# A change to a kernel

A Trainium2 kernel in raw Bass. Each change is traced through the code before it is run; then its result is given, and at the end why.

## The inputs

The reference program's inputs, by name, type and shape:

~~~text
L0_attn_a_x: float32 [16, 512, 256]
L0_attn_a_ln_gamma: float32 [256]
L0_attn_a_ln_beta: float32 [256]
L0_attn_a_Wq: float32 [256, 256]
L0_attn_a_bq: float32 [256]
L0_attn_a_Wk: float32 [256, 256]
L0_attn_a_bk: float32 [256]
L0_attn_a_Wv: float32 [256, 256]
L0_attn_a_bv: float32 [256]
L0_attn_a_Wo: float32 [256, 256]
L0_attn_a_bo: float32 [256]
L0_attn_b_Wq: float32 [256, 256]
L0_attn_b_bq: float32 [256]
L0_attn_b_Wk: float32 [256, 256]
L0_attn_b_bk: float32 [256]
L0_attn_b_Wv: float32 [256, 256]
L0_attn_b_bv: float32 [256]
L0_attn_b_Wo: float32 [256, 256]
L0_attn_b_bo: float32 [256]
L0_attn_b_pos_bias: float32 [16, 1023]
L0_ffn_w_gate: float32 [704, 256]
L0_ffn_w_up: float32 [704, 256]
L0_ffn_w_down: float32 [256, 704]
~~~

## The kernel

This version passes the check below. Parts that the changes do not touch are left out, as marked.

~~~python
import concourse.bass as bass
from concourse import mybir
from contextlib import ExitStack
FP32 = mybir.dt.float32
BF16 = mybir.dt.bfloat16
ALU = mybir.AluOpType
ACT = mybir.ActivationFunctionType
AX = mybir.AxisListType
P = 128
B, L, D = 16, 512, 256
H = 16
DH = D // H
NT = L // P
DT = D // P
HT = H // DT
G = 4
# ... lines 17 to 23 stand in the diff
K_PARTS = (0, 1, 0, 1, 2, 0)
# ... lines 25 to 31 stand in the diff
F = 704
BLK = 16
FT = (F + P - 1) // P
HALF = F // 2
NTOK = B * L // P
NGU = 2 * F // P
ROUND = float(2 ** 22)
UNTIE = 1.0 - 2.0 ** -23
def at(index, per, n):
    return index * per + n
# ... lines 42 to 44 left out
def prepare_weights(nc, w_gate, w_up, w_down, wgu_t, wd_t, ident):
    sems = []
    with ExitStack() as ctx:
        ctx.callback(release, nc, sems)
        def sb(name, shape, dt=FP32):
            return ctx.enter_context(nc.sbuf_tensor(name, shape, dt))
        def sem(name):
            sems.append(nc.alloc_semaphore(name))
            return sems[-1]
        wide = max(NGU * D, DT * FT * P)
        w = [sb("w_gu", [P, NGU * D]), sb("w_dn", [P, DT * FT * P])]
        norm = sb("w_norm", [P, NGU * D])
# ... lines 57 to 59 left out
        amax, scale, inverse = (sb(f"w_{n}", [P, nblk]) for n in ("amax", "scale", "inverse"))
        tp = [ctx.enter_context(nc.psum_tensor(f"w_tp{i}", [P, 4, P], FP32)) for i in range(2)]
        loaded = [sem("w_gu_loaded"), sem("w_dn_loaded")]
        ident_set = sem("ident_set")
        normed = sem("w_normed")
# ... lines 65 to 105 left out
        def _(dve):
# ... lines 107 to 111 left out
            for i, n in enumerate((NGU * D, DT * FT * P)):
# ... lines 113 to 129 left out
                dve.tensor_tensor(wv, nv, spread(scale), ALU.mult).then_inc(quantised, 1)
                dve.wait_ge(quantised, i + 1)
        @block.tensor
        def _(pe):
            pe.wait_ge(ident_set, 2)
            n = 0
            for i, part in enumerate((jobs, jobs_dn)):
                pe.wait_ge(quantised, i + 1)
                for src, _ in part:
                    if n >= 2:
                        pe.wait_ge(copied, n - 1)
                    pe.transpose(tp[n % 2][:, 0, :], src, ident[:, :]).then_inc(transposed, 1)
                    n += 1
def attention(nc, name, rotary, x_src, x_dst, scratch, ident, w, vecs, tables):
    sems = []
    with ExitStack() as ctx:
        ctx.callback(release, nc, sems)
        def sb(n, shape, dt=FP32):
            return ctx.enter_context(nc.sbuf_tensor(f"{name}_{n}", shape, dt))
        def sem(n):
            sems.append(nc.alloc_semaphore(f"{name}_{n}"))
            return sems[-1]
        def ps(n, shape):
            return ctx.enter_context(nc.psum_tensor(f"{name}_{n}", shape, FP32))
        norms = 2 if rotary else 1
        heads_in_table = 1 if rotary else H
        weight = {k: sb(f"w_{k}", [P, DT, D]) for k in w}
        vec = {k: sb(f"v_{k}", [P, DT]) for k in vecs}
        bv_row, bo_row = sb("bv_row", [P, D]), sb("bo_row", [P, D])
        table = sb("table", [P, heads_in_table, TAB])
# ... lines 160 to 166 stand in the diff
        rope_c, rope_s = (sb("rope_c", [P, L]), sb("rope_s", [P, L])) if rotary else (None, None)
        qk, rest = sb("qk", [P, L]), sb("rest", [P, L])
        parts = sb("parts", [P, 2, NPART, L], BF16)
# ... lines 170 to 186 stand in the diff
        set_up = sem("set_up")
        flipped, flip_copied = sem("flipped"), sem("flip_copied")
        x_loaded, x_stored = sem("x_loaded"), sem("x_stored")
        stats_done, aggr_done = sem("stats_done"), sem("aggr_done")
        eps_added, rstd_done = sem("eps_added"), sem("rstd_done")
        normed = sem("normed")
        zt_done, zt_copied = sem("zt_done"), sem("zt_copied")
        proj_done, roped = sem("proj_done"), sem("roped")
        qk_ready = sem("qk_ready")
# ... lines 196 to 221 stand in the diff
                      (bo_row[:, :], tables["bo"].unsqueeze(0).to_broadcast([P, D]))]
            if rotary:
                loads += [(cos[:, :], tables["cos"]), (sin[:, :], tables["sin"])]
# ... lines 225 to 232 stand in the diff
                sp.wait_ge(lo_done, at(p, NI, i + 1))
                sp.dma_start(scratch[i].rearrange("a p n -> p a n"), parts[:, i % 2, :, :])\
                    .then_inc(parts_saved[i % 2], 16)
            def load_stacks(p, t):
                for saved in parts_saved:
                    sp.wait_ge(saved, at(p, 16 * NI // 2, 16 * t + 16))
                for stack, order, i in ((q_stack[t], Q_PARTS, 2 * t), (k_stack[t], K_PARTS, 2 * t + 1)):
                    for slot, part in enumerate(order):
                        sp.dma_start(stack[DH * slot:DH * (slot + 1), :, :],
                                     scratch[i][part].rearrange("(h d) n -> d h n", d=DH))\
# ... lines 243 to 257 stand in the diff
                    save_item(b + 1, 1)
                    sp.wait_ge(scored, at(b, STEPS, STEPS // 2))
                    sp.sem_inc(dma_gate, 1)
                    load_stacks(b + 1, 0)
# ... lines 262 to 277 stand in the diff
            pool.memset(eps4[:, :], LN_EPS).then_inc(set_up, 1)
            pool.memset(power4[:, :], -0.5).then_inc(set_up, 1)
            pool.memset(values[:, :, :, :], 0.0).then_inc(set_up, 1)
            pool.wait_ge(set_up, 3)
            pool.memset(values[:, :, :, DH:DH + 1], 1.0).then_inc(set_up, 1)
            if rotary:
                pool.memset(table[:, :, :], 0.0).then_inc(set_up, 1)
                pool.wait_ge(set_up, 5)
                pool.affine_select(out=table[:, 0, :], in_=table[:, 0, :], compare_op=ALU.is_ge, fill=MASKED,
                                   base=L - P, pattern=[[-1, TAB]], channel_multiplier=1).then_inc(set_up, 1)
            else:
                pool.memset(flip[:, :], 0.0).then_inc(set_up, 1)
                pool.wait_ge(set_up, 5)
# ... lines 291 to 297 stand in the diff
                pool.wait_ge(eps_added, at(p, norms, k + 1))
                pool.tensor_tensor(rstd[:, k, :], var_eps[:, k, :], power4[:, :], ALU.pow).then_inc(rstd_done, 1)
            def rotate(p, i):
                pool.wait_ge(roped, at(p, 2 * NI, 2 * i + 2))
# ... lines 302 to 335 stand in the diff
                dve.wait_ge(stats_done, at(p, norms, k + 1))
                dve.sem_inc(gate, 1)
                for t in range(NT):
                    ins = dve.bn_aggr(mv[:, k, t, :], stats[:, k, t, :])
# ... lines 340 to 359 stand in the diff
                if i:
                    dve.wait_ge(qk_ready, at(p, NI, i))
# ... lines 362 to 405 stand in the diff
                dve.tensor_tensor(heads_out[:, qt, g * G * DH:(g + 1) * G * DH].rearrange("p (j d) -> p j d", j=G),
                                  turned_o[:, :, 0:DH],
                                  denom[:, v % 2, :].unsqueeze(2).to_broadcast([P, G, DH]), ALU.mult)\
                    .then_inc(unit_done, 1)
# ... lines 410 to 515 stand in the diff
                    act.wait_ge(flipped, n + 1)
# ... lines 517 to 649 stand in the diff
                        pe.wait_ge(flip_copied, n - 1)
                    pe.matmul(s_ps[n % 2][:, 0:TAB // 2], flip[:, :],
# ... lines 652 to 686 stand in the diff
        ctx.callback(release, nc, sems)
        def sb(n, shape, dt=FP32):
            return ctx.enter_context(nc.sbuf_tensor(f"{name}_{n}", shape, dt))
        def sem(n):
            sems.append(nc.alloc_semaphore(f"{name}_{n}"))
            return sems[-1]
        def ps(n, shape):
            return ctx.enter_context(nc.psum_tensor(f"{name}_{n}", shape, FP32))
        XB, HB = 2 * D // BLK, F // BLK
        x_in, x_res, x_out = sb("x_in", [P, 2, D]), sb("x_res", [P, 2, D]), sb("x_out", [P, 2, D])
# ... lines 697 to 726 left out
        gate, dma_gate = sem("gate"), sem("dma_gate")
# ... lines 728 to 807 left out
        def _(dve):
            def z_norm_stats(i):
                dve.wait_ge(x_loaded, 16 * i + 16)
                for c in range(2):
                    ins = dve.bn_stats(stats[:, c, :], x_in[:, c, :])
# ... lines 813 to 815 left out
                for c in range(2):
                    ins = dve.bn_aggr(mv[:, c, :], stats[:, c, :])
# ... lines 818 to 951 left out
            def turn_z(i, first=False):
                if not first:
                    pe.wait_ge(z_copied, i)
                pe.wait_ge(z_ready, i + 1)
                for c in range(2):
                    for j in range(DT):
                        ins = pe.transpose(zt_ps[:, c, j, :], z_dq[:, c * D + j * P:c * D + (j + 1) * P], ident[:, :])
                ins.then_inc(z_turned, 1)
# ... lines 960 to 1005 left out
        ident = ctx.enter_context(nc.sbuf_tensor("ident", [P, P], FP32))
# ... lines 1007 to 1054 left out
~~~

## The check

Each version is built for the chip and then run in the instruction-level simulator with its race detector on. The run must end, and the outputs must be finite and agree with the reference within bounds. A version can fail by a data race, a semaphore race, a deadlock, NaN or inf, wrong values, a read of memory that it has not written, or a refusal by the build. The simulator fills memory that was never written with NaN and refuses most reads of bytes that still belong to an earlier tile. The race detector takes semaphore waits and drains, with what follows from them, as order. Queue order serves between TensorE's matmuls and transposes, except in the row-tile case below; on another engine it does not order a compute instruction's write after an earlier compute instruction's read, whatever the distance. It also counts as data races, when nothing orders them, two engines on one PSUM bank and 32-partition quadrant, reads included; two matmuls from different row tiles of one tiling mode into one bank and quadrant; and two Pool instructions in which different Q7 cores both read or both write the same 16 partitions, the cores being counted from each operand's start partition. A wait on an engine's compute instruction covers its earlier compute instructions. Most reads of SBUF or PSUM bytes last written under another tensor's name are refused, padding included.

## Change 1, to the kernel above

~~~diff
--- before.py
+++ after.py
@@ -17,7 +17,6 @@
 VW = 32
 UNITS = (H // G) * NT
 STEPS = UNITS * G
-PAIRS = STEPS // 2
 TAB = L + L - P
 NPART = 3
 Q_PARTS = (0, 0, 1, 1, 0, 2)
@@ -25,7 +24,18 @@
 SLOTS = len(Q_PARTS)
 KROWS = SLOTS * DH
 LOADS = 16 * 2 * SLOTS
-ITEM0, ITEM_GAP = 19, 10
+RING = 4
+LAG = 4
+O_FIRST = 9
+O_LAST = O_FIRST + NT - 1
+O_TURN = O_LAST + 2
+V_SLOT = (0, 4)
+Z_SLOT = (8, 28)
+HEADS_SLOT = (12, 16)
+OUT_SLOT = (20, 24)
+ITEM_SLOT = (32, 40, 48, 56)
+TAIL = OUT_SLOT[1] + 2
+ACT_EVERY = {True: 0, False: 4}
 LN_EPS = 1e-5
 SCALE = 0.25
 MASKED = -4e9
@@ -160,7 +170,7 @@
         cos, sin = (sb("cos", [P, L]), sb("sin", [P, L])) if rotary else (None, None)
         flip = None if rotary else sb("flip", [P, P])
         eps4, power4 = sb("eps4", [P, NT]), sb("power4", [P, NT])
-        x_in, y, z = sb("x_in", [P, NT, D]), sb("y", [P, NT, D]), sb("z", [P, NT, D])
+        x_in, y, z = sb("x_in", [P, NT, D]), sb("y", [P, NT, D]) if rotary else None, sb("z", [P, NT, D])
         stats, mv = sb("stats", [P, norms, NT, 6]), sb("mv", [P, norms, NT, 2])
         var_eps, rstd = sb("var_eps", [P, norms, NT]), sb("rstd", [P, norms, NT])
         zt = sb("zt", [P, DT, L])
@@ -170,17 +180,18 @@
         q_stack = [sb(f"q_stack{t}", [KROWS, HT, L], BF16) for t in range(DT)]
         k_stack = [sb(f"k_stack{t}", [KROWS, HT, L], BF16) for t in range(DT)]
         values = sb("values", [P, NT, H, VW])
-        biased = sb("biased", [P, 2, L])
-        top = sb("top", [P, 4])
-        shifted = sb("shifted", [P, 4, L])
+        late_values = sb("late_values", [P, NT, G, DH])
+        biased = sb("biased", [P, RING, L])
+        top = sb("top", [P, RING])
+        shifted = sb("shifted", [P, RING, L])
         probs = sb("probs", [P, 2, G, NT, P])
         o_sb = sb("o_sb", [P, P])
         denom = sb("denom", [P, 2, G])
         heads_out = sb("heads_out", [P, NT, D])
         heads_t = sb("heads_t", [P, DT, L])
-        x_res, res_sum, x_out = sb("x_res", [P, NT, D]), sb("res_sum", [P, NT, D]), sb("x_out", [P, NT, D])
-        s_ps = [ps(f"s_ps{i}", [P, L]) for i in range(2)]
-        t_ps = [ps(f"t_ps{i}", [P, 2, L]) for i in range(2)]
+        x_res, res_next, x_out = (sb(n, [P, NT, D]) for n in ("x_res", "res_next", "x_out"))
+        s_ps = [ps(f"s_ps{i}", [P, L]) for i in range(RING)]
+        t_ps = [ps(f"t_ps{i}", [P, L]) for i in range(2)]
         o_ps = ps("o_ps", [P, L])
         misc = ps("misc", [P, L])
         const_loaded = sem("const_loaded")
@@ -196,26 +207,49 @@
         hi_done, rest_done, mid_done, lo_done = (sem(n) for n in ("hi_done", "rest_done", "mid_done", "lo_done"))
         parts_saved = [sem(f"parts_saved{i}") for i in range(2)]
         stack_loaded = [sem(f"stack_loaded{t}") for t in range(DT)]
-        v_proj, v_ready = sem("v_proj"), sem("v_ready")
-        scored, biased_done, shift_done = sem("scored"), sem("biased_done"), sem("shift_done")
+        v_proj, v_ready, late_ready = sem("v_proj"), sem("v_ready"), sem("late_ready")
+        scored, biased_done = sem("scored"), sem("biased_done")
+        dve_shifted, act_shifted = sem("dve_shifted"), sem("act_shifted")
         turned, probs_ready, pv_done = sem("turned"), sem("probs_ready"), sem("pv_done")
         o_copied, o_turned = sem("o_copied"), sem("o_turned")
         denom_done, unit_done = sem("denom_done"), sem("unit_done")
         ht_done, ht_copied = sem("ht_done"), sem("ht_copied")
         out_proj, out_added = sem("out_proj"), sem("out_added")
-        res_summed, res_done = sem("res_summed"), sem("res_done")
-        gate, dma_gate = sem("gate"), sem("dma_gate")
+        res_taken, res_done = sem("res_taken"), sem("res_done")
+        gate, dma_gate, pool_gate = sem("gate"), sem("dma_gate"), sem("pool_gate")
         block = ctx.enter_context(nc.Block())
         x_src_v = x_src.rearrange("b (t p) d -> b p t d", p=P)
         x_dst_v = x_dst.rearrange("b (t p) d -> b p t d", p=P)
         uses = 2 if rotary else 1
+        HI = 5 if rotary else 1
         items = [("q", 0), ("k", 0), ("q", 1), ("k", 1)]
         NI = len(items)
+        n_const = 16 * (len(w) + len(vecs) + (4 if rotary else 3))
         def width(u):
             return P * (u % NT + 1) if rotary else L
+        def on_act(n):
+            return ACT_EVERY[rotary] and n % ACT_EVERY[rotary] == ACT_EVERY[rotary] - 1
+        def shifts(b, n):
+            every = ACT_EVERY[rotary]
+            if not every:
+                return at(b, STEPS, n), 0
+            return at(b, STEPS - STEPS // every, n - n // every), at(b, STEPS // every, n // every)
+        def since(eng, sem, value):
+            if not isinstance(value, int) or value > 0:
+                eng.wait_ge(sem, value)
+        class Body:
+            def __init__(self, first=False, prep=True, tail=False):
+                self.first, self.prep, self.tail = first, prep, tail
+            def runs(self, n):
+                return (not self.first) if n < 0 else not self.tail
+        def bodies(eng, body):
+            body(0, Body(first=True))
+            with eng.Fori(1, B - 1) as b:
+                body(b, Body())
+            body(B - 1, Body(prep=False))
+            body(B, Body(prep=False, tail=True))
         @block.sync
         def _(sp):
-            n_const = 0
             loads = [(weight[k][:, :, :], w[k].rearrange("(t p) n -> p t n", p=P)) for k in w]
             loads += [(vec[k][:, :], vecs[k]) for k in vecs]
             loads += [(bv_row[:, :], tables["bv"].unsqueeze(0).to_broadcast([P, D])),
@@ -225,8 +259,6 @@
             else:
                 src = tables["bias"]
                 loads += [(table[:, :, :], bass.AP(src.tensor, 0, [[1, P], [src.shape[1], H], [1, TAB]]))]
-            for dst, src in loads:
-                sp.dma_start(dst, src).then_inc(const_loaded, 16)
             def load_x(b):
                 sp.dma_start(x_in[:, :, :], x_src_v[b, :, :, :]).then_inc(x_loaded, 16)
             def save_item(p, i):
@@ -243,15 +275,30 @@
                             .then_inc(stack_loaded[t], 16)
             sp.sem_inc(x_stored, 16)
             load_x(0)
+            for dst, src in loads:
+                sp.dma_start(dst, src).then_inc(const_loaded, 16)
             for t in range(DT):
                 save_item(0, 2 * t)
                 save_item(0, 2 * t + 1)
                 load_stacks(0, t)
-            def body(b, last):
-                if not last:
-                    sp.wait_ge(res_done, b + 1)
+            def body(b, kind):
+                if kind.prep:
+                    sp.wait_ge(res_taken, b + 1)
                     sp.sem_inc(dma_gate, 1)
                     load_x(b + 1)
+                if kind.runs(0) and not kind.first:
+                    sp.wait_ge(stack_loaded[1], at(b, LOADS, 0))
+                    sp.sem_inc(dma_gate, 1)
+                    save_item(b, 3)
+                    sp.sem_inc(dma_gate, 1)
+                    sp.wait_ge(scored, at(b, STEPS, 0))
+                    sp.sem_inc(dma_gate, 1)
+                    load_stacks(b, 1)
+                if not kind.first:
+                    sp.wait_ge(out_added, at(b, 2, 0))
+                    sp.sem_inc(dma_gate, 1)
+                    sp.dma_start(x_dst_v[b - 1, :, :, :], x_out[:, :, :]).then_inc(x_stored, 16)
+                if kind.prep:
                     sp.wait_ge(stack_loaded[0], at(b, LOADS, LOADS))
                     sp.sem_inc(dma_gate, 1)
                     save_item(b + 1, 0)
@@ -262,16 +309,7 @@
                     sp.wait_ge(stack_loaded[1], at(b, LOADS, LOADS))
                     sp.sem_inc(dma_gate, 1)
                     save_item(b + 1, 2)
-                    save_item(b + 1, 3)
-                    sp.wait_ge(scored, at(b, STEPS, STEPS))
-                    sp.sem_inc(dma_gate, 1)
-                    load_stacks(b + 1, 1)
-                sp.wait_ge(out_added, at(b, 2, 2))
-                sp.sem_inc(dma_gate, 1)
-                sp.dma_start(x_dst_v[b, :, :, :], x_out[:, :, :]).then_inc(x_stored, 16)
-            with sp.Fori(0, B - 1) as b:
-                body(b, False)
-            body(B - 1, True)
+            bodies(sp, body)
             sp.wait_ge(x_stored, 16 * B + 16)
         @block.gpsimd
         def _(pool):
@@ -291,7 +329,8 @@
                 pool.affine_select(out=flip[:, :], in_=flip[:, :], compare_op=ALU.not_equal, fill=1.0,
                                    base=1 - P, pattern=[[1, P]], channel_multiplier=1).then_inc(set_up, 1)
             pool.wait_ge(set_up, 6)
-            pool.wait_ge(const_loaded, 16 * (len(w) + len(vecs) + (4 if rotary else 3)))
+            pool.wait_ge(const_loaded, n_const)
+            bo = bo_row[:, :].unsqueeze(1).to_broadcast([P, NT, D])
             def norm_scale(p, k):
                 pool.wait_ge(aggr_done, at(p, norms, k + 1))
                 pool.tensor_tensor(var_eps[:, k, :], mv[:, k, :, 1], eps4[:, :], ALU.add).then_inc(eps_added, 1)
@@ -302,34 +341,40 @@
                 if i:
                     pool.wait_ge(rest_done, at(p, NI, i))
                 pool.tensor_tensor(qk[:, :], rope_c[:, :], rope_s[:, :], ALU.add).then_inc(qk_ready, 1)
-            def residual(p, first):
-                bo = bo_row[:, :].unsqueeze(1).to_broadcast([P, NT, D])
-                if not first:
-                    pool.wait_ge(out_added, at(p - 1, 2, 2))
+            def take_residual(p):
                 pool.wait_ge(normed, at(p, norms, norms))
+                since(pool, res_done, p)
+                other = y[:, :, :] if rotary else bo
+                pool.tensor_tensor(res_next[:, :, :], x_in[:, :, :], other, ALU.add).then_inc(res_taken, 1)
+            def residual(b):
+                pool.wait_ge(res_taken, b + 1)
+                since(pool, out_added, at(b, 2, 0))
                 if rotary:
-                    pool.tensor_tensor(res_sum[:, :, :], x_in[:, :, :], y[:, :, :], ALU.add).then_inc(res_summed, 1)
-                    pool.wait_ge(res_summed, p + 1)
-                    pool.tensor_tensor(x_res[:, :, :], res_sum[:, :, :], bo, ALU.add).then_inc(res_done, 1)
+                    pool.tensor_tensor(x_res[:, :, :], res_next[:, :, :], bo, ALU.add).then_inc(res_done, 1)
                 else:
-                    pool.tensor_tensor(x_res[:, :, :], x_in[:, :, :], bo, ALU.add).then_inc(res_done, 1)
-            def prepare(p, first):
-                for k in range(norms):
-                    norm_scale(p, k)
-                if rotary:
-                    for i in range(NI):
-                        rotate(p, i)
-                residual(p, first)
-            prepare(0, True)
-            with pool.Fori(1, B) as p:
-                prepare(p, False)
+                    pool.sem_inc(pool_gate, 1)
+                    pool.tensor_copy(x_res[:, :, :], res_next[:, :, :]).then_inc(res_done, 1)
+            for k in range(norms):
+                norm_scale(0, k)
+            take_residual(0)
+            for i in range(NI if rotary else 0):
+                rotate(0, i)
+            def body(b, kind):
+                if kind.prep:
+                    for k in range(norms):
+                        norm_scale(b + 1, k)
+                if kind.runs(0):
+                    residual(b)
+                if kind.prep:
+                    take_residual(b + 1)
+                    for i in range(NI if rotary else 0):
+                        rotate(b + 1, i)
+            bodies(pool, body)
         @block.vector
         def _(dve):
-            def norm(p, k, source, out, first):
+            def norm(p, k, source):
                 if k == 0:
                     dve.wait_ge(x_loaded, at(p, 16, 16))
-                    if not first:
-                        dve.wait_ge(res_done, p)
                 for t in range(NT):
                     ins = dve.bn_stats(stats[:, k, t, :], source[:, t, :])
                 ins.then_inc(stats_done, 1)
@@ -340,20 +385,16 @@
                 ins.then_inc(aggr_done, 1)
             def norm_apply(p, k, source, out):
                 dve.wait_ge(rstd_done, at(p, norms, k + 1))
+                since(dve, res_taken, p)
                 for t in range(NT):
                     ins = dve.tensor_scalar(out[:, t, :], source[:, t, :], mv[:, k, t, 0:1], rstd[:, k, t:t + 1],
                                             ALU.subtract, ALU.mult)
                 ins.then_inc(normed, 1)
-            def norm_first(p, first=False):
-                norm(p, 0, x_in, y, first)
             def norm_second(p):
                 norm_apply(p, 0, x_in, y if rotary else z)
                 if rotary:
                     dve.wait_ge(normed, at(p, norms, 1))
-                    norm(p, 1, y, z, True)
-            def norm_third(p):
-                if rotary:
-                    norm_apply(p, 1, y, z)
+                    norm(p, 1, y)
             def rope(p, i, n):
                 kind, t = items[i]
                 out, by, tab = (rope_c, kind, cos) if n == 0 else (rope_s, kind + "s", sin)
@@ -362,44 +403,48 @@
                 dve.wait_ge(proj_done, at(p, uses * NI, uses * i + n + 1))
                 dve.scalar_tensor_tensor(out=out[:, :], in0=misc[:, :], scalar=vec["b" + by][:, t:t + 1],
                                          in1=tab[:, :], op0=ALU.add, op1=ALU.mult).then_inc(roped, 1)
-            def split_rest(p, i, first=False):
+            def split_rest(p, i):
                 dve.wait_ge(hi_done, at(p, NI, i + 1))
-                if not first:
-                    dve.wait_ge(lo_done, at(p, NI, i))
+                since(dve, lo_done, at(p, NI, i))
                 dve.tensor_tensor(rest[:, :], qk[:, :], parts[:, i % 2, 0, :], ALU.subtract).then_inc(rest_done, 1)
             def split_low(p, i):
                 dve.wait_ge(mid_done, at(p, NI, i + 1))
                 dve.tensor_tensor(parts[:, i % 2, 2, :], rest[:, :], parts[:, i % 2, 1, :], ALU.subtract)\
                     .then_inc(lo_done, 1)
-            def value_bias(p, k):
+            def value_bias(p, k, first):
                 dve.wait_ge(v_proj, at(p, 2, k + 1))
                 src = misc[:, :].rearrange("p (t h d) -> p t h d", t=2, h=H)
+                bv = bv_row[:, :].rearrange("p (h d) -> p h d", h=H)
+                early = H if first else H - G
                 for t in range(2):
-                    ins = dve.tensor_tensor(values[:, 2 * k + t, :, 0:DH], src[:, t, :, :],
-                                            bv_row[:, :].rearrange("p (h d) -> p h d", h=H), ALU.add)
+                    if not first:
+                        dve.tensor_tensor(late_values[:, 2 * k + t, :, :], src[:, t, early:H, :], bv[:, early:H, :],
+                                          ALU.add)
+                    ins = dve.tensor_tensor(values[:, 2 * k + t, 0:early, 0:DH], src[:, t, 0:early, :],
+                                            bv[:, 0:early, :], ALU.add)
                 ins.then_inc(v_ready, 1)
-            def bias_max(b, s):
-                u = s // G
-                n, first = width(u), L - P - P * (u % NT)
-                head = (u // NT) * G + s % G
-                if s >= 2:
-                    dve.wait_ge(shift_done, at(b, STEPS, s - 1))
-                dve.wait_ge(scored, at(b, STEPS, s + 1))
+            def bias_max(b, n):
+                u = n // G
+                keys, first = width(u), L - P - P * (u % NT)
+                head = (u // NT) * G + n % G
+                by_dve, by_act = shifts(b, n - RING + 1)
+                since(dve, act_shifted if on_act(n) else dve_shifted, by_act if on_act(n) else by_dve)
+                dve.wait_ge(scored, at(b, STEPS, n + 1))
                 dve.sem_inc(gate, 1)
-                dve.tensor_tensor_reduce(out=biased[:, s % 2, 0:n], in0=s_ps[s % 2][:, 0:n],
-                                         in1=table[:, 0 if rotary else head, first:first + n],
+                dve.tensor_tensor_reduce(out=biased[:, n % RING, 0:keys], in0=s_ps[n % RING][:, 0:keys],
+                                         in1=table[:, 0 if rotary else head, first:first + keys],
                                          scale=SCALE, scalar=-3.0e38, op0=ALU.add, op1=ALU.max,
-                                         accum_out=top[:, s % 4:s % 4 + 1]).then_inc(biased_done, 1)
-            def shift(b, s):
-                n = width(s // G)
-                if s >= 4:
-                    dve.wait_ge(turned, at(b, STEPS, s - 3))
-                dve.wait_ge(biased_done, at(b, STEPS, s + 1))
-                dve.tensor_scalar(shifted[:, s % 4, 0:n], biased[:, s % 2, 0:n], top[:, s % 4:s % 4 + 1], None,
-                                  ALU.subtract).then_inc(shift_done, 1)
+                                         accum_out=top[:, n % RING:n % RING + 1]).then_inc(biased_done, 1)
+            def shift(b, n):
+                m = n % STEPS
+                keys = width(m // G)
+                since(dve, turned, at(b, STEPS, n - RING + 1))
+                dve.wait_ge(biased_done, at(b, STEPS, n + 1))
+                dve.tensor_scalar(shifted[:, m % RING, 0:keys], biased[:, m % RING, 0:keys],
+                                  top[:, m % RING:m % RING + 1], None, ALU.subtract).then_inc(dve_shifted, 1)
             def normalise(b, v):
-                g, qt = v // NT, v % NT
-                turned_o = o_ps[:, P:2 * P].rearrange("p (j d) -> p j d", j=G)
+                g, qt = v % UNITS // NT, v % NT
+                turned_o = misc[:, 0:P].rearrange("p (j d) -> p j d", j=G)
                 dve.wait_ge(o_turned, at(b, UNITS, v + 1))
                 dve.reciprocal(denom[:, v % 2, :], turned_o[:, :, DH]).then_inc(denom_done, 1)
                 dve.wait_ge(denom_done, at(b, UNITS, v + 1))
@@ -410,106 +455,115 @@
             def add_out(b, k):
                 if k == 0:
                     dve.wait_ge(res_done, b + 1)
+                    dve.wait_ge(x_stored, 16 * b + 16)
                 dve.wait_ge(out_proj, at(b, 2, k + 1))
                 dve.tensor_tensor(x_out[:, 2 * k:2 * k + 2, :], misc[:, :].rearrange("p (t d) -> p t d", t=2),
                                   x_res[:, 2 * k:2 * k + 2, :], ALU.add).then_inc(out_added, 1)
-            def item(p, i):
-                if rotary:
-                    rope(p, i, 0)
-                    rope(p, i, 1)
-                split_rest(p, i, i == 0)
-                split_low(p, i)
-            dve.wait_ge(const_loaded, 16 * (len(w) + len(vecs) + (4 if rotary else 3)))
+            dve.wait_ge(const_loaded, n_const)
             dve.wait_ge(set_up, 6)
-            norm_first(0, True)
+            norm(0, 0, x_in)
             norm_second(0)
-            norm_third(0)
+            if rotary:
+                norm_apply(0, 1, y, z)
             for i in range(NI):
-                item(0, i)
+                for n in range(2 if rotary else 0):
+                    rope(0, i, n)
+                split_rest(0, i)
+                split_low(0, i)
             for k in range(2):
-                value_bias(0, k)
+                value_bias(0, k, True)
             if not rotary:
                 dve.wait_ge(flip_copied, 2 * H)
-            def body(b, last):
-                for s in range(STEPS + 8):
-                    if s < STEPS:
+            def body(b, kind):
+                for s in range(TAIL if kind.tail else STEPS):
+                    if kind.runs(s):
                         bias_max(b, s)
-                    if 1 <= s <= STEPS:
+                    if kind.runs(s - 1) and not on_act(s - 1):
                         shift(b, s - 1)
-                    if s >= 10 and (s - 10) % G == 0 and (s - 10) // G < UNITS:
-                        normalise(b, (s - 10) // G)
-                    if not last:
-                        if s == 6:
-                            norm_first(b + 1)
-                        if s == 9:
+                    if s % G == O_TURN % G and kind.runs(s - O_TURN):
+                        normalise(b, (s - O_TURN) // G)
+                    if kind.runs(0) and not kind.first:
+                        if s == 0:
+                            split_low(b, NI - 1)
+                        for k in range(2):
+                            if s == V_SLOT[k] + 1:
+                                value_bias(b, k, False)
+                    if not kind.first:
+                        for k in range(2):
+                            if s == OUT_SLOT[k] + 1:
+                                add_out(b - 1, k)
+                    if kind.prep:
+                        if s == 3:
+                            norm(b + 1, 0, x_in)
+                        if s == 5:
                             norm_second(b + 1)
-                        if s == 12:
-                            norm_third(b + 1)
+                        if s == 7 and rotary:
+                            norm_apply(b + 1, 1, y, z)
                         for i in range(NI):
-                            base = ITEM0 + ITEM_GAP * i
-                            if rotary and s == base + 1:
-                                rope(b + 1, i, 0)
-                            if rotary and s == base + 3:
-                                rope(b + 1, i, 1)
-                            if s == base + 6:
+                            for n in range(2 if rotary else 0):
+                                if s == ITEM_SLOT[i] + 4 * n:
+                                    rope(b + 1, i, n)
+                            if s == ITEM_SLOT[i] + HI + 1:
                                 split_rest(b + 1, i)
-                            if s == base + 9:
+                            if i < NI - 1 and s == ITEM_SLOT[i] + HI + 4:
                                 split_low(b + 1, i)
-                dve.wait_ge(x_stored, 16 * b + 16)
-                for k in range(2):
-                    add_out(b, k)
-                if not last:
-                    for k in range(2):
-                        value_bias(b + 1, k)
-            with dve.Fori(0, B - 1) as b:
-                body(b, False)
-            body(B - 1, True)
+            bodies(dve, body)
         @block.scalar
         def _(act):
-            def copy_zt(p, j, first):
-                if j == 0 and not first:
-                    act.wait_ge(v_proj, at(p, 2, 0))
+            def copy_zt(p, j):
+                if j == 0:
+                    since(act, v_proj, at(p, 2, 0))
                 act.wait_ge(zt_done, at(p, DT, j + 1))
                 if rotary:
                     act.activation(zt[:, j, :], misc[:, :], ACT.Identity, scale=vec["gamma"][:, j:j + 1],
                                    bias=vec["beta"][:, j:j + 1]).then_inc(zt_copied, 1)
                 else:
                     act.activation(zt[:, j, :], misc[:, :], ACT.Copy).then_inc(zt_copied, 1)
-            def split_high(p, i, first):
+            def split_high(p, i):
                 kind, t = items[i]
                 if not rotary:
                     act.wait_ge(proj_done, at(p, NI, i + 1))
-                    if i:
-                        act.wait_ge(rest_done, at(p, NI, i))
+                    since(act, rest_done, at(p, NI, i))
                     act.activation(qk[:, :], misc[:, :], ACT.Identity, bias=vec["b" + kind][:, t:t + 1])\
                         .then_inc(qk_ready, 1)
                 act.wait_ge(qk_ready, at(p, NI, i + 1))
-                if not (first and i < 2):
-                    act.wait_ge(parts_saved[i % 2], at(p, 16 * NI // 2, 16 * (i // 2)))
+                since(act, parts_saved[i % 2], at(p, 16 * NI // 2, 16 * (i // 2)))
                 act.activation(parts[:, i % 2, 0, :], qk[:, :], ACT.Copy).then_inc(hi_done, 1)
             def split_mid(p, i):
                 act.wait_ge(rest_done, at(p, NI, i + 1))
                 act.activation(parts[:, i % 2, 1, :], rest[:, :], ACT.Copy).then_inc(mid_done, 1)
-            def exps(b, r):
-                u = r // 2
-                n = width(u)
-                if u >= 2 and r % 2 == 0:
-                    act.wait_ge(pv_done, at(b, UNITS, u - 1))
-                act.wait_ge(turned, at(b, STEPS, 2 * r + 2))
-                act.activation(probs[:, u % 2, 2 * (r % 2):2 * (r % 2) + 2, 0:n // P, :],
-                               t_ps[r % 2][:, :, 0:n].rearrange("p h (k q) -> p h k q", q=P),
-                               ACT.Exp).then_inc(probs_ready, 1)
+            def shift(b, n):
+                m = n % STEPS
+                keys = width(m // G)
+                since(act, turned, at(b, STEPS, n - RING + 1))
+                act.wait_ge(biased_done, at(b, STEPS, n + 1))
+                act.activation(shifted[:, m % RING, 0:keys], biased[:, m % RING, 0:keys], ACT.Identity,
+                               scale=-1.0, bias=top[:, m % RING:m % RING + 1]).then_inc(act_shifted, 1)
+            def exps(b, n):
+                m = n % STEPS
+                u = m // G
+                keys = width(u)
+                if m % G == 0:
+                    since(act, pv_done, at(b, UNITS, n // G - 1))
+                act.wait_ge(turned, at(b, STEPS, n + 1))
+                act.activation(probs[:, u % 2, m % G, 0:keys // P, :],
+                               t_ps[m % 2][:, 0:keys].rearrange("p (k q) -> p k q", q=P),
+                               ACT.Exp, scale=-1.0 if on_act(m) else 1.0).then_inc(probs_ready, 1)
             def copy_o(b, v):
                 act.wait_ge(pv_done, at(b, UNITS, v + 1))
                 act.activation(o_sb[:, :], o_ps[:, 0:P], ACT.Copy).then_inc(o_copied, 1)
+            def place_late_values(b):
+                act.wait_ge(pv_done, at(b, UNITS, 0))
+                act.wait_ge(v_ready, at(b, 2, 2))
+                act.activation(values[:, :, H - G:H, 0:DH], late_values[:, :, :, :], ACT.Copy).then_inc(late_ready, 1)
             def copy_heads(b, j):
                 act.wait_ge(ht_done, at(b, DT, j + 1))
                 act.activation(heads_t[:, j, :], misc[:, :], ACT.Copy).then_inc(ht_copied, 1)
-            act.wait_ge(const_loaded, 16 * (len(w) + len(vecs) + (4 if rotary else 3)))
+            act.wait_ge(const_loaded, n_const)
             for j in range(DT):
-                copy_zt(0, j, True)
+                copy_zt(0, j)
             for i in range(NI):
-                split_high(0, i, True)
+                split_high(0, i)
                 split_mid(0, i)
             if not rotary:
                 for n in range(2 * H):
@@ -517,133 +571,129 @@
                     act.activation(table[:, n // 2, (n % 2) * (TAB // 2):(n % 2 + 1) * (TAB // 2)],
                                    s_ps[n % 2][:, 0:TAB // 2], ACT.Copy, scale=1.0 / SCALE)\
                         .then_inc(flip_copied, 1)
-            def body(b, last):
-                for r in range(PAIRS + 2):
-                    if r < PAIRS:
-                        exps(b, r)
-                    if r >= 2 and r % 2 == 0 and (r - 2) // 2 < UNITS:
-                        copy_o(b, (r - 2) // 2)
-                    if not last:
-                        if r == 6:
-                            copy_zt(b + 1, 0, False)
-                        if r == 7:
-                            copy_zt(b + 1, 1, False)
+            def body(b, kind):
+                for s in range(TAIL if kind.tail else STEPS):
+                    if kind.runs(s - LAG):
+                        exps(b, s - LAG)
+                    if kind.runs(s - 1) and on_act(s - 1):
+                        shift(b, s - 1)
+                    n = s - (O_LAST + 1)
+                    if n % G == 0 and kind.runs(n):
+                        copy_o(b, n // G)
+                    if s == 11 and kind.runs(0) and not kind.first:
+                        place_late_values(b)
+                    for j in range(DT):
+                        if s == HEADS_SLOT[j] and not kind.first:
+                            copy_heads(b - 1, j)
+                    if kind.prep:
+                        for j in range(DT):
+                            if s == Z_SLOT[j]:
+                                copy_zt(b + 1, j)
                         for i in range(NI):
-                            base = (ITEM0 + ITEM_GAP * i) // 2
-                            if r == base + 1:
-                                split_high(b + 1, i, False)
-                            if r == base + 3:
+                            if s == ITEM_SLOT[i] + HI:
+                                split_high(b + 1, i)
+                            if s == min(ITEM_SLOT[i] + HI + 2, STEPS - 1):
                                 split_mid(b + 1, i)
-                for j in range(DT):
-                    copy_heads(b, j)
-            with act.Fori(0, B - 1) as b:
-                body(b, False)
-            body(B - 1, True)
+            bodies(act, body)
         @block.tensor
         def _(pe):
-            def turn_z(p, j, first):
-                if j == 0:
-                    if not first:
-                        pe.wait_ge(v_ready, at(p - 1, 2, 2))
-                    pe.wait_ge(normed, at(p, norms, norms))
-                else:
-                    pe.wait_ge(zt_copied, at(p, DT, j))
+            def turn_z(p, j):
+                pe.wait_ge(normed, at(p, norms, norms))
                 for t in range(NT):
                     ins = pe.transpose(misc[:, t * P:(t + 1) * P], z[:, t, j * P:(j + 1) * P], ident[:, :])
                 ins.then_inc(zt_done, 1)
             def project(p, i, n):
                 kind, t = items[i]
-                m = uses * i + n
-                if m == 0:
-                    pe.wait_ge(zt_copied, at(p, DT, DT))
-                elif rotary:
-                    pe.wait_ge(roped, at(p, 2 * NI, m))
-                else:
-                    pe.wait_ge(qk_ready, at(p, NI, m))
+                pe.wait_ge(zt_copied, at(p, DT, DT))
                 wt = weight[kind + "s" * n]
                 for j in range(DT):
                     ins = pe.matmul(misc[:, :], wt[:, j, t * P:(t + 1) * P], zt[:, j, :],
                                     start=(j == 0), stop=(j == DT - 1))
                 ins.then_inc(proj_done, 1)
-            def project_v(p, k, first):
-                if k:
-                    pe.wait_ge(v_ready, at(p, 2, k))
-                elif first:
-                    pe.wait_ge(roped if rotary else qk_ready, uses * NI)
-                else:
-                    pe.wait_ge(out_added, at(p - 1, 2, 2))
+            def project_v(p, k):
                 for t in range(2):
                     for j in range(DT):
                         ins = pe.matmul(misc[:, t * D:(t + 1) * D], zt[:, j, (2 * k + t) * P:(2 * k + t + 1) * P],
                                         weight["v"][:, j, :], start=(j == 0), stop=(j == DT - 1))
                 ins.then_inc(v_proj, 1)
-            def score(b, s):
-                u = s // G
-                head, n = (u // NT) * G + s % G, width(u)
+            def score(b, n):
+                u = n // G
+                head, keys = (u // NT) * G + n % G, width(u)
                 t, h, qt = head // HT, head % HT, u % NT
-                if s == 0:
+                if n == 0:
                     pe.wait_ge(stack_loaded[0], at(b, LOADS, LOADS))
-                if s == STEPS // 2:
+                if n == STEPS // 2:
                     pe.wait_ge(stack_loaded[1], at(b, LOADS, LOADS))
-                if s >= 2:
-                    pe.wait_ge(biased_done, at(b, STEPS, s - 1))
-                pe.matmul(s_ps[s % 2][:, 0:n], q_stack[t][:, h, qt * P:(qt + 1) * P], k_stack[t][:, h, 0:n],
+                since(pe, biased_done, at(b, STEPS, n - RING + 1))
+                pe.matmul(s_ps[n % RING][:, 0:keys], q_stack[t][:, h, qt * P:(qt + 1) * P], k_stack[t][:, h, 0:keys],
                           start=True, stop=True).then_inc(scored, 1)
-            def turn(b, s):
-                r = s // 2
-                if s % 2 == 0 and r >= 2:
-                    pe.wait_ge(probs_ready, at(b, PAIRS, r - 1))
-                pe.wait_ge(shift_done, at(b, STEPS, s + 1))
-                for k in range(width(s // G) // P):
-                    ins = pe.transpose(t_ps[r % 2][:, s % 2, k * P:(k + 1) * P],
-                                       shifted[:, s % 4, k * P:(k + 1) * P], ident[:, :])
+            def turn(b, n):
+                m = n % STEPS
+                since(pe, probs_ready, at(b, STEPS, n - 1))
+                by_dve, by_act = shifts(b, n + 1)
+                pe.wait_ge(act_shifted if on_act(m) else dve_shifted, by_act if on_act(m) else by_dve)
+                for k in range(width(m // G) // P):
+                    ins = pe.transpose(t_ps[m % 2][:, k * P:(k + 1) * P],
+                                       shifted[:, m % RING, k * P:(k + 1) * P], ident[:, :])
                 ins.then_inc(turned, 1)
-            def weigh(b, v):
-                if v:
-                    pe.wait_ge(unit_done, at(b, UNITS, v))
-                pe.wait_ge(probs_ready, at(b, PAIRS, 2 * v + 2))
-                tiles = width(v) // P
-                for k in range(tiles):
+            def weigh(b, v, k):
+                u = v % UNITS
+                tiles = width(u) // P
+                if k == 0:
+                    since(pe, o_copied, at(b, UNITS, v))
+                    pe.wait_ge(probs_ready, at(b, STEPS, G * v + G))
+                    if u == UNITS - NT:
+                        since(pe, late_ready, b if v >= 0 else b - 1)
+                if k < tiles:
                     for j in range(G):
-                        ins = pe.matmul(o_ps[VW * j:VW * (j + 1), 0:P], values[:, k, (v // NT) * G + j, :],
-                                        probs[:, v % 2, j, k, :], start=(k == 0), stop=(k == tiles - 1),
+                        ins = pe.matmul(o_ps[VW * j:VW * (j + 1), 0:P], values[:, k, (u // NT) * G + j, :],
+                                        probs[:, u % 2, j, k, :], start=(k == 0), stop=(k == tiles - 1),
                                         tile_position=(0, VW * j))
-                ins.then_inc(pv_done, 1)
+                    if k == tiles - 1:
+                        ins.then_inc(pv_done, 1)
             def turn_o(b, v):
                 pe.wait_ge(o_copied, at(b, UNITS, v + 1))
-                pe.transpose(o_ps[:, P:2 * P], o_sb[:, :], ident[:, :]).then_inc(o_turned, 1)
-            def turn_heads(b, j, last):
-                if j == 0:
-                    pe.wait_ge(unit_done, at(b, UNITS, UNITS))
-                    if not last:
-                        if rotary:
-                            pe.wait_ge(roped, at(b + 1, 2 * NI, 2 * NI))
-                        else:
-                            pe.wait_ge(qk_ready, at(b + 1, NI, NI))
-                else:
-                    pe.wait_ge(ht_copied, at(b, DT, j))
+                pe.transpose(misc[:, 0:P], o_sb[:, :], ident[:, :]).then_inc(o_turned, 1)
+            def turn_heads(b, j):
                 for t in range(NT):
                     ins = pe.transpose(misc[:, t * P:(t + 1) * P], heads_out[:, t, j * P:(j + 1) * P], ident[:, :])
                 ins.then_inc(ht_done, 1)
             def project_out(b, k):
-                if k == 0:
-                    pe.wait_ge(ht_copied, at(b, DT, DT))
-                else:
-                    pe.wait_ge(out_added, at(b, 2, k))
+                pe.wait_ge(ht_copied, at(b, DT, DT))
                 for t in range(2):
                     for j in range(DT):
                         ins = pe.matmul(misc[:, t * D:(t + 1) * D], heads_t[:, j, (2 * k + t) * P:(2 * k + t + 1) * P],
                                         weight["o"][:, j, :], start=(j == 0), stop=(j == DT - 1))
                 ins.then_inc(out_proj, 1)
-            pe.wait_ge(const_loaded, 16 * (len(w) + len(vecs) + (4 if rotary else 3)))
+            def slot_reader(b, s, kind):
+                if kind.runs(0) and not kind.first and s in V_SLOT:
+                    return v_ready, at(b, 2, V_SLOT.index(s) + 1)
+                if not kind.first and s in HEADS_SLOT:
+                    return ht_copied, at(b - 1, DT, HEADS_SLOT.index(s) + 1)
+                if not kind.first and s in OUT_SLOT:
+                    return out_added, at(b - 1, 2, OUT_SLOT.index(s) + 1)
+                if kind.prep and s in Z_SLOT:
+                    return zt_copied, at(b + 1, DT, Z_SLOT.index(s) + 1)
+                if kind.prep and s >= ITEM_SLOT[0]:
+                    m = (s - ITEM_SLOT[0]) // 4
+                    if rotary:
+                        return roped, at(b + 1, 2 * NI, m + 1)
+                    if m % 2 == 0:
+                        return qk_ready, at(b + 1, NI, m // 2 + 1)
+                return None
+            pe.wait_ge(const_loaded, n_const)
             pe.wait_ge(set_up, 6)
             for j in range(DT):
-                turn_z(0, j, True)
+                since(pe, zt_copied, j)
+                turn_z(0, j)
             for i in range(NI):
                 for n in range(uses):
+                    since(pe, roped if rotary else qk_ready, uses * i + n)
                     project(0, i, n)
+            pe.wait_ge(roped if rotary else qk_ready, uses * NI)
             for k in range(2):
-                project_v(0, k, True)
+                since(pe, v_ready, k)
+                project_v(0, k)
             if not rotary:
                 for n in range(2 * H):
                     if n >= 2:
@@ -652,35 +702,43 @@
                               table[:, n // 2, (n % 2) * (TAB // 2):(n % 2 + 1) * (TAB // 2)],
                               start=True, stop=True).then_inc(flipped, 1)
                 pe.wait_ge(flip_copied, 2 * H)
-            def body(b, last):
-                for s in range(STEPS + 6):
-                    if s < STEPS:
+            pe.wait_ge(v_ready, 2)
+            def body(b, kind):
+                for s in range(TAIL if kind.tail else STEPS):
+                    if kind.runs(s):
                         score(b, s)
-                    if 2 <= s < STEPS + 2:
-                        turn(b, s - 2)
-                    if s >= 7 and (s - 7) % G == 0 and (s - 7) // G < UNITS:
-                        weigh(b, (s - 7) // G)
-                    if s >= 9 and (s - 9) % G == 0 and (s - 9) // G < UNITS:
-                        turn_o(b, (s - 9) // G)
-                    if not last:
-                        if s == 15:
-                            turn_z(b + 1, 0, False)
-                        if s == 17:
-                            turn_z(b + 1, 1, False)
+                    if kind.runs(s - LAG):
+                        turn(b, s - LAG)
+                    n = s - O_FIRST
+                    if kind.runs(n):
+                        weigh(b, n // G, n % G)
+                    if s % G == O_TURN % G and kind.runs(s - O_TURN):
+                        reader = slot_reader(b, s - 2, kind)
+                        if reader:
+                            pe.wait_ge(*reader)
+                        turn_o(b, (s - O_TURN) // G)
+                    if s % G == 0 and slot_reader(b, s, kind):
+                        n = s - 2 - O_TURN
+                        if kind.runs(n):
+                            pe.wait_ge(unit_done, at(b, UNITS, n // G + 1))
+                        before = slot_reader(b, s - 4, kind)
+                        if not kind.runs(n) and before:
+                            pe.wait_ge(*before)
+                        for k in range(2):
+                            if s == V_SLOT[k] and not kind.first and kind.runs(0):
+                                project_v(b, k)
+                            if s == OUT_SLOT[k] and not kind.first:
+                                project_out(b - 1, k)
+                        for j in range(DT):
+                            if s == HEADS_SLOT[j] and not kind.first:
+                                turn_heads(b - 1, j)
+                            if s == Z_SLOT[j] and kind.prep:
+                                turn_z(b + 1, j)
                         for i in range(NI):
                             for n in range(uses):
-                                if s == ITEM0 + ITEM_GAP * i + 2 * n:
+                                if kind.prep and s == ITEM_SLOT[i] + 4 * n:
                                     project(b + 1, i, n)
-                for j in range(DT):
-                    turn_heads(b, j, last)
-                for k in range(2):
-                    project_out(b, k)
-                if not last:
-                    for k in range(2):
-                        project_v(b + 1, k, False)
-            with pe.Fori(0, B - 1) as b:
-                body(b, False)
-            body(B - 1, True)
+            bodies(pe, body)
 def feed_forward(nc, name, x_src, x_dst, ident, wgu_t, wd_t):
     sems = []
     with ExitStack() as ctx:
~~~

### Trace

1. Hunks in order.
- Constants: PAIRS goes; RING=4, LAG=4, O_FIRST=9, O_LAST=12, O_TURN=14, slot tables and TAIL=26 arrive.
- SBUF: `y` only when rotary; `biased` and `top` grow to rings of 4; `late_values` and `res_next` are new.
- PSUM: `s_ps` 4 banks, `t_ps` 2 banks, `o_ps` and `misc` one each.
- Semaphores: `shift_done` becomes `dve_shifted`/`act_shifted`; `late_ready`, `res_taken`, `pool_gate` are new.
- Helpers: `on_act`, `shifts`, `since`, and `bodies`, which runs body 0, a loop, body B-1 and a tail body B.
- SP: constants load after x; item 3 and stack 1 move into the next body.
- Pool: the residual is split into take and finish.
- DVE, ACT, PE: steps now cross the batch boundary with negative n; `turn_o` moves from `o_ps` to `misc`.

2. PSUM space: 4 + 2 + 1 + 1 = 8 banks of 2 KiB per partition, each [P, 512] FP32 tile being one bank. That is exactly the PSUM size. SBUF gains 1 KiB (`late_values`), 4 KiB (`biased`) and a few bytes of `top`, and loses `y` when not rotary. The total cannot be formed from the printed lines.

3. Ring counts. `bias_max(b, n)` overwrites slot n%4, last used by n-4, and needs shifts of all indices below n-3. With every=4, n=0: `shifts(b,-3)` gives 48b-2. The previous batch's DVE shifts of 60, 61, 62 are numbers 48b-2, 48b-1, 48b, so index 60 is covered. n=3 gives `act_shifted` 16b, which covers index 63. `shift` waits `turned` n-3, `turn` waits `probs_ready` n-1, `exps` waits `pv_done` n//G-1; each equals the last reader plus one. The ACT shift gives top minus biased, and `exps` uses scale -1, so the sign agrees.

4. Late values. Do heads 12 to 15 get overwritten while units 13 to 15 of the old batch still run at s=0..8? `value_bias` puts them in `late_values`, and `place_late_values` waits `pv_done` 16b and `v_ready` 2b+2. Unit 12 waits `late_ready` b, raised once in each of bodies 1..B-1. Heads 0 to 11 were last read at s=56 of the old body, before the `project_v` that `v_proj` announces. `late_values` is reread safely: PE waited for `late_ready` before the next `v_proj`.

5. SP order in body b: `res_taken` b+1 comes from Pool's previous body or prologue; `save_item(b,3)` needs `lo_done` 4b+4, raised by DVE at s=0; stack 1 needs `scored` 64b; `out_added` 2b comes from DVE s=25, before scores at s=32 need stack 1, which is already issued. `add_out(b-1)` needs `x_stored` 16b, which is the initial 16 plus b-1 stores. No cycle shows. Pool's `residual(b)` waits `out_added` 2b at s=25 and rotations are needed only after s=36, so that also advances.

6. `o_sb`. With one tile (rotary, u%4=0), `pv_done` for v rises at PE step 9+4v, before `turn_o(v-1)` at 10+4v reads `o_sb`. Can `copy_o(v)` overwrite it? ACT at step 13+4v first runs `exps(9+4v)`, whose `turned` wait covers PE up to step 13+4v. In the tail, `copy_o` runs at s=1, 5, 9 for units 13, 14, 15. At s=1 `exps(-3)` still covers it; unit 14 ends with k=2 at PE s=3, after `turn_o` at s=2; unit 15 ends at s=8, after s=6. Ordered.

7. `misc` in the first body. Slot 8 writes it with `turn_z`; `turn_o(0)` at s=14 has no reader wait, since `slot_reader(12)` is None there. It waits `o_copied` 1, and ACT issues `copy_zt` at s=8 before `copy_o` at s=13, and a wait on an engine's compute instruction covers its earlier compute instructions. Covered.

8. `misc` in a middle body between two `turn_o` with no slot between. `turn_o` at step s overwrites columns that `normalise` of the previous unit reads on DVE at step s-4. The score wait reaches only `bias_max(s-4)`, issued before that `normalise` in the same DVE step. But `turn(s-4)` in the same PE step waits for DVE `shift(s-4)`, since s-4 is 2 modulo 4 and so never on ACT. DVE issues that shift at step s-3, after `normalise`. The order therefore exists, but it hangs on `turn` running.

9. Does `turn` run in the tail? `kind.runs(s - LAG)` with tail holds only for s<4; `score` runs not at all. `turn_o` runs while s-14<0, at s=2, 6, 10, for v=-3, -2, -1. At s=4 and s=8 `slot_reader` gives None: `V_SLOT` asks `kind.runs(0)`, false in the tail; `HEADS_SLOT` is (12,16), `OUT_SLOT` (20,24); the rest ask `prep`. So neither `pe.wait_ge(unit_done, ...)` nor a reader wait is issued before s=12.

10. Follow PE at tail s=6: `turn_o(B,-2)` waits `o_copied` 16B-1, then `pe.transpose(misc[:, 0:P], ...)`. Who reads `misc` just before? DVE tail s=2, `normalise(B,-3)`: the reciprocal of `turned_o[:, :, DH]` and the `tensor_tensor` ending in `unit_done`. Can PE learn of these another way?
- PE's last DVE wait is `turn(-1)` at s=3. When rotary, `dve_shifted` 64B comes from DVE step 0, before `normalise(-3)`. When not, index -1 is on ACT, and `turn(-2)` waited for a shift from the previous body.
- `weigh(-1)` at s=5 waits `o_copied` and `probs_ready`, both ACT.
- ACT `copy_o(-2)` waits only `pv_done`, from PE; tail `exps` wait `turned` and `pv_done`, also PE. `place_late_values` is off in the tail.
- Nobody in this path waits `unit_done` or `denom_done` except DVE itself, until PE's slot 12.
So the PE write and the DVE reads of the same 128 columns have no order. s=10 repeats it with `normalise(-2)`.

11. The bytes overlap, and both use the same bank and quadrants. The PSUM page of the Trainium skill says the hardware does not arbitrate a TensorE write against a VectorE access on one bank and quadrant. Lucky timing does not give the detector an order.

12. Remaining places. Tail slots 12, 16, 20, 24 wait `unit_done` 16B, then each earlier slot's reader. `heads_out`: `turn_heads` j=1 at s=16 reads columns 128 and up, while units 0 to 3 write columns 0 to 63, after `o_turned` from PE s=14, later than j=0 at s=12. `res_next` is held by `res_done` and `res_taken`. These close.

13. Forecast: the batch loop is ordered, with counts that agree. The tail drops the `turn` that carried the hidden order between `normalise` and the next `turn_o` on `misc`, and nothing replaces it. The missing order is there on every schedule, so a data race on `misc` is expected, first in the tail of the first attention call.

Verdict before the run: it fails with a data race (chance of passing: 5 in 100).

### Result

The version failed with a data race.

~~~text
PsumBankConflict: PSUM bank conflict (core 0): PE WRITE(a_misc) and the earlier DVE READ(a_misc) both use PSUM bank 7, partitions 0-31, and nothing orders them: the earlier instruction is DVE instruction #4392 and engine PE is only synchronized with DVE instructions through #4390.
Prior Instruction I-2645 : DVE TensorTensor wait:S[a_denom_done]>=254 out=[dt.float32@a_heads_out_set+448:[[1024, 128], [1, 64]]] in=[dt.float32@a_misc_set:[[512, 128], [32, 4], [1, 16]], dt.float32@a_denom_set+4:[[8, 128], [1, 4], [0, 16]]] op=AluOpType.mult  update:S[a_unit_done]++1
Current Instruction I-5846 :  PE Matmult wait:S[a_o_copied]>=255 out=[dt.float32@a_misc_set:[[512, 128], [1, 128]]] in=[dt.float32@ident_set:[[128, 128], [1, 128]], dt.float32@a_o_sb_set:[[128, 128], [1, 128]]] start_tensor_calc=True stop_tensor_calc=True is_transpose=True tile_size=(128, 128) tile_position=(0, 0)  update:S[a_o_turned]++1
~~~

## Trying a fix

Step 10 found it: `o_copied` >= 255 marks the PE `turn_o(B, -2)`, and DVE #4392, after `denom_done` >= 254, is `normalise(B, -3)`; PE knows DVE only through #4390. `turn_o` must wait for the previous unit's `unit_done`, which also covers s=10.

~~~diff
--- before.py
+++ after.py
@@ -653,4 +653,5 @@
                         ins.then_inc(pv_done, 1)
             def turn_o(b, v):
+                since(pe, unit_done, at(b, UNITS, v))
                 pe.wait_ge(o_copied, at(b, UNITS, v + 1))
                 pe.transpose(misc[:, 0:P], o_sb[:, :], ident[:, :]).then_inc(o_turned, 1)
~~~

Unit v-1 raises `unit_done` to 16b+v, so tail s=6 waits for 254 and s=10 for 255, after the last DVE read of `misc`. At b=0, v=0 `since` skips the wait. In full bodies `turn(s - 4)` already implies the order, so a deadlock is unlikely; in the tail that `normalise` needs only the preceding `turn_o`. The main risk is a second fault hidden behind this one, in left-out lines or later in the tail. Chance of passing: 85 in 100.

The patched version passed the check.

The run confirms that the fault is gone in the simulator (the patched version was not run on a chip). The wait cures it; in full bodies it repeats an order already there, so only the tail loses an overlap, the racing one. Besides `o_turned` from the preceding `turn_o`, that `normalise` waits only `denom_done`, which DVE raises itself. `copy_o` could carry the wait instead, untested.

## Why change 1 failed

The deciding rule, in the check and the Trainium skill's PSUM page, is that PE and DVE may not share a bank and quadrant unordered. Before the change `weigh`, for v above 0, waited `unit_done` at `at(b, UNITS, v)` ahead of `turn_o(v)`; the change made that wait `o_copied`. The page reports collisions with wrong reads, so on a chip an unlucky schedule could give wrong values (not run).

The trace in hindsight. Step 10 decided it: it followed PE at tail s=6 and found no wait that brings `unit_done` to PE. Steps 8 and 9 hold as well: the first found what carried the order, the second where it stops. Steps 1 and 2 are false on `top`: it was `[P, 4]` before and `[P, RING]` is also `[P, 4]`, so it neither grows nor adds bytes; nothing later rests on that. Step 12 is false on the tail slots: only slot 12 waits `unit_done` 16B there, and slots 16, 20 and 24 wait only the earlier slot's reader, because `kind.runs(n)` is false. The order holds all the same, since slot 12 comes first in the PE queue. Step 10's "s=10 repeats it" was not reached by the failing run; the patched version has a wait there too. The failing run settles nothing about the later closes; the pass of the patched version supports those in steps 3 to 7 and 12, in the simulator only. That `a` is the first attention call rests on left-out lines, so it is likely. Step 2 left the SBUF total open; the build completed.

To carry over. When a software pipeline gets a drain body with some stages switched off, check for each remaining PSUM access what orders it after the other engines' last accesses to the same bank and quadrant, and whether that order came through a wait in a stage that no longer runs.
